# A change to a kernel

A Trainium2 kernel in raw Bass. Each change is traced through the code before it is run; then its result is given, and at the end why.

## The inputs

From the reference program:

~~~python
kernel_name = 'mk_decoder_preln_d2_seqx_r8_85d0f6'
~~~

The reference program's inputs, by name, type and shape:

~~~text
x: float32 [4, 256, 256]
ctx_512: float32 [4, 256, 64]
mask_SxS2_bk1: bool [256, 256]
mask_BxS2_bf0: bool [4, 256]
L0_attn_Wq: float32 [3, 256, 256]
L0_attn_Wk: float32 [3, 256, 256]
L0_attn_Wv: float32 [3, 256, 256]
L0_attn_fc_w: float32 [256, 256]
L0_attn_fc_b: float32 [256]
L0_xattn_W_k: float32 [64, 64]
L0_xattn_b_k: float32 [64]
L0_xattn_ln_gamma: float32 [256]
L0_xattn_ln_beta: float32 [256]
L0_ffn_W_up: float32 [16, 448, 256]
L0_ffn_W_gate: float32 [16, 448, 256]
L0_ffn_W_down: float32 [16, 256, 448]
L0_ffn_gate_inp: float32 [16, 256]
L1_attn_Wq: float32 [256, 256]
L1_attn_Wk: float32 [256, 256]
L1_attn_Wv: float32 [256, 256]
L1_attn_Wb: float32 [256, 16]
L1_attn_bb: float32 [16]
L1_attn_Wo: float32 [256, 256]
L1_xattn_Wq: float32 [64, 64]
L1_xattn_bq: float32 [64]
L1_xattn_Wk: float32 [64, 64]
L1_xattn_bk: float32 [64]
L1_ffn_gate_w: float32 [256, 64]
L1_ffn_gate_proj: float32 [64, 256, 96]
L1_ffn_up_proj: float32 [64, 256, 96]
L1_ffn_down_proj: float32 [64, 96, 256]
~~~

## The kernel

This version passes the check below. Parts that the changes do not touch are left out, as marked.

~~~python
from contextlib import ExitStack
import numpy as np
import concourse.bass as bass
from concourse import mybir
F32 = mybir.dt.float32
F32R = mybir.dt.float32r
BF16 = mybir.dt.bfloat16
F16 = mybir.dt.float16
I32 = mybir.dt.int32
U8 = mybir.dt.uint8
ALU = mybir.AluOpType
ACT = mybir.ActivationFunctionType
AX = mybir.AxisListType
P = 128
B, S, C = 4, 256, 256
TOKENS = B * S
TILES = TOKENS // P
TPB = S // P
# ... lines 19 to 39 left out
        def _(pool):
            for semaphore in k.used:
                pool.sem_clear(semaphore)
# ... lines 43 to 46 left out
    def link(instruction):
        count[0] += 1
        instruction.then_inc(semaphore, 1)
        engine.wait_ge(semaphore, count[0])
    return link
def rsqrt(dve, link, out, v, t):
    link(dve.tensor_scalar(t.bitcast(I32), v.bitcast(I32), 1, None, ALU.logical_shift_right))
    link(dve.tensor_scalar(out.bitcast(I32), t.bitcast(I32), -1.0, float(0x5F3759DF), ALU.mult, ALU.add))
    for _ in range(3):
        link(dve.tensor_tensor(t, out, out, ALU.mult))
        link(dve.tensor_tensor(t, t, v, ALU.mult))
        link(dve.tensor_scalar(t, t, -0.5, 1.5, ALU.mult, ALU.add))
# ... lines 59 to 61 left out
        last = pe.matmul(out, stationary[a], moving[b], start=start and n == 0, stop=stop and n == 2,
                         skip_group_check=True)
    return last
def prologue(nc, k, io, norm):
    ctx = k.ctx
    sb = lambda name, shape, dt: ctx.enter_context(nc.sbuf_tensor(name, shape, dt))
    sem = lambda name: stage_semaphore(nc, k, name)
    with ExitStack() as own:
        tmp = lambda name, shape, dt: own.enter_context(nc.sbuf_tensor(name, shape, dt))
# ... lines 71 to 76 left out
        scores_x = tmp("scores_x_sb", [P, TILES, S], F32)
# ... lines 78 to 88 left out
        with nc.Block() as block:
            @block.sync
            def _(sp):
                sp.dma_start(ctx_t[0:DC, :], io["ctx_t"]).then_inc(loaded_ctx, 16)
                sp.dma_start(k.x[:], io["x"].rearrange("b (t p) c -> p (b t) c", p=P)).then_inc(x_in, 16)
                for tile, w, bias in ((wkv, io["x0_wt"], io["x0_b"]), (wqx, io["x1_wqt"], io["x1_bq"]), (wkx, io["x1_wkt"], io["x1_bk"])):
                    sp.dma_start(tile[0:DC, :], w).then_inc(loaded_ctx, 16)
                    sp.dma_start(tile[DC:DC + 1, :], bias.rearrange("(a n) -> a n", a=1)).then_inc(loaded_ctx, 16)
                for tile, w in ((wq, io["a0_wq"]), (wk, io["a0_wk"]), (wv, io["a0_wv"])):
                    sp.dma_start(tile[:], w.rearrange("h (k p) e -> p h k e", p=P)).then_inc(loaded_w, 16)
                sp.dma_start(fct[:], io["a0_fct"].rearrange("(k p) c -> p k c", p=P)).then_inc(loaded_w, 16)
                sp.wait_ge(high_out, len(jobs))
                sp.dma_start(k.scores_x, scores_x[:]).then_inc(k.scores_x_out, 16)
                sp.wait_ge(k.scores_x_out, 16)
            @block.gpsimd
            def _(pool):
                pool.memset(k.ident[:], 0.0).then_inc(ident_set, 1)
                pool.wait_ge(ident_set, 1)
                pool.affine_select(out=k.ident[:], in_=k.ident[:], compare_op=ALU.not_equal, fill=1.0, base=0,
                                   pattern=[[-1, P]], channel_multiplier=1).then_inc(ident_set, 1)
# ... lines 109 to 145 left out
            def _(act):
                for n, (kind, i) in enumerate(jobs):
                    bank = k.ps[:, n % 8, :]
                    act.wait_ge(product, n + 1)
                    if kind in (KVT, QX, KX):
                        out = {KVT: k.kv_t, QX: q_x, KX: k_x}[kind]
                        act.activation(out[:, i * 512:(i + 1) * 512], bank[0:DC, :], ACT.Copy).then_inc(high_out, 1)
                    elif kind == KV:
                        act.activation(k.kv[:].rearrange("p t d -> p (t d)"), bank, ACT.Copy).then_inc(high_out, 1)
                    elif kind == SC:
                        act.activation(scores_x[:, i * TPB:(i + 1) * TPB, :].rearrange("p t s -> p (t s)"), bank,
                                       ACT.Copy, scale=float(DC) ** -0.5).then_inc(high_out, 1)
                    elif kind == M_:
                        act.activation(k.m_[0][:, i, :, :].rearrange("p a c -> p (a c)"), bank, ACT.Copy,
                                       scale=float(C) ** -0.5).then_inc(high_out, 1)
                    else:
                        act.activation(k.g_[0][:, i, :, :].rearrange("p a c -> p (a c)"), bank, ACT.Copy)\
# ... lines 163 to 165 left out
            def _(dve):
                dve.memset(k.one[:], 1.0)
                dve.memset(ctx_t[DC:DC + 1, :], 1.0).then_inc(ones_set, 1)
                dve.wait_ge(x_in, 16)
                norm.normalise(dve)
                for n in splits:
                    kind, i = jobs[n]
                    dve.wait_ge(high_out, n + 1)
                    half = k.m_ if kind == M_ else k.g_
                    dve.scalar_tensor_tensor(
                        out=half[1][:, i, :, :].rearrange("p a c -> p (a c)"), in0=k.ps[:, n % 8, :],
                        scalar=float(C) ** -0.5 if kind == M_ else 1.0,
                        in1=half[0][:, i, :, :].rearrange("p a c -> p (a c)").bitcast(F32),
                        op0=ALU.mult, op1=ALU.subtract).then_inc(low_out, 1)
                norm.split_low(dve)
# ... lines 181 to 184 left out
class LayerNorm:
    def __init__(self, nc, k, name):
        sem = lambda what: stage_semaphore(nc, k, f"{name}_{what}")
        self.k = k
        self.stats, self.step, self.normed = sem("stats"), sem("step"), sem("normed")
        self.turned, self.high_out, self.low_out = sem("turned"), sem("high"), sem("low")
    def normalise(self, dve):
        k, stats, normed = self.k, self.stats, self.normed
        st, mv, rstd, t = k.ln_stats, k.ln_mv, k.ln_rstd, k.ln_t
        link = make_link(dve, self.step)
# ... lines 195 to 200 left out
        link(dve.tensor_scalar(k.ln_v[:], mv[:, :, 1], LN_EPS, None, ALU.add))
# ... lines 202 to 215 left out
            pe.wait_ge(normed, i + 1)
            if i >= 4:
                pe.wait_ge(low_out, i - 3)
            for c in range(KC):
                last = pe.transpose(k.ps[:, i % 4, c * P:(c + 1) * P], k.xn[:, i, c * P:(c + 1) * P], k.ident[:])
            last.then_inc(turned, 1)
    def split_high(self, act):
        k, turned, high_out = self.k, self.turned, self.high_out
        for i in range(TILES):
            act.wait_ge(turned, i + 1)
# ... lines 226 to 232 stand in the diff
        def _(sp):
            if fetch is not None:
                fetch(sp)
        @block.gpsimd
        def _(pool):
            if prepare is not None:
                prepare(pool)
        @block.vector
        def _(dve):
            norm.normalise(dve)
            norm.split_low(dve)
        @block.tensor
        def _(pe):
# ... lines 246 to 251 stand in the diff
    with ExitStack() as own:
        tmp = lambda name, shape, dt: own.enter_context(nc.sbuf_tensor(name, shape, dt))
        y = [[tmp(f"a0_y{h}{s}", [P, KC, TOKENS], F32R) for s in range(2)] for h in range(AH)]
        e32 = tmp("a0_e32", [P, 2, TPB, S], F32)
        e = [tmp(f"a0_e{s}", [P, 2, TPB, S], F32R) for s in range(2)]
        v32 = tmp("a0_v32", [P, 2, TPB, C], F32)
        v = [tmp(f"a0_v{s}", [P, 2, TPB, C], F32R) for s in range(2)]
        nmax = tmp("a0_nmax", [P, 2, TPB], F32)
        den = tmp("a0_den", [P, 2, TPB], F32)
        rden = tmp("a0_rden", [P, 2, TPB], F32)
# ... lines 262 to 264 left out
        scored, maxed, exped, e_high, e_low = sem("scored"), sem("maxed"), sem("exped"), sem("e_high"), sem("e_low")
        valued, v_done, summed, added, step = sem("valued"), sem("v_done"), sem("summed"), sem("added"), sem("step")
# ... lines 267 to 269 left out
        with nc.Block() as block:
            @block.sync
            def _(sp):
                sp.dma_start(fcb[:], io["a0_fcb"].rearrange("(a n) -> a n", a=1).broadcast_to([P, C])).then_inc(bias_in, 16)
            @block.gpsimd
            def _(pool):
                pool.wait_ge(bias_in, 16)
                for t in range(TILES):
                    last = pool.tensor_tensor(k.x[:, t, :], k.x[:, t, :], fcb[:], ALU.add)
                last.then_inc(biased, 1)
            @block.tensor
            def _(pe):
# ... lines 282 to 305 left out
                for n, (b, h) in enumerate(its):
                    if n >= 2:
                        pe.wait_ge(exped, n - 1)
# ... lines 309 to 330 left out
            def _(act):
                for n, (h, m, half) in enumerate(y_jobs):
                    act.wait_ge(y_product, n + 1)
                    act.activation(y[h][0][:, m, half * 512:(half + 1) * 512], k.ps[:, n % 4, :], ACT.Copy)\
                       .then_inc(y_high, 1)
                for n, (b, h) in enumerate(its):
                    act.wait_ge(maxed, n + 1)
                    if n >= 2:
                        act.wait_ge(e_low, n - 1)
                        act.wait_ge(v_done, n - 1)
                    for m in range(TPB):
                        last = act.activation(e32[:, n % 2, m, :], k.ps[:, 4 + n % 2, m * S:(m + 1) * S], ACT.Exp,
                                              bias=nmax[:, n % 2, m:m + 1], accum_out=den[:, n % 2, m:m + 1])
                    last.then_inc(exped, 1)
                    act.wait_ge(exped, n + 1)
                    if n >= 2:
                        act.wait_ge(summed, n - 1)
                    act.activation(e[0][:, n % 2, :, :], e32[:, n % 2, :, :], ACT.Copy).then_inc(e_high, 1)
            @block.vector
            def _(dve):
                link = make_link(dve, step)
# ... lines 352 to 356 left out
                def add(b):
# ... lines 358 to 361 left out
                    dve.tensor_tensor(xb, k.ps[:, b % 2, :].rearrange("p (t c) -> p t c", t=TPB), xb, ALU.add)\
                       .then_inc(added, 1)
                def maxima(n):
                    dve.wait_ge(scored, n + 1)
                    if n >= 2:
                        dve.wait_ge(exped, n - 1)
# ... lines 368 to 370 left out
                for n, (b, h) in enumerate(its):
                    if n + 1 < len(its):
                        maxima(n + 1)
                    dve.wait_ge(exped, n + 1)
# ... lines 375 to 388 left out
                    if h == 0 and b >= 1:
                        add(b - 1)
                add(B - 1)
def cross0(nc, k, io, weights):
    sem = lambda what: stage_semaphore(nc, k, f"x0_{what}")
    with ExitStack() as own:
        tmp = lambda name, shape, dt: own.enter_context(nc.sbuf_tensor(name, shape, dt))
# ... lines 396 to 403 left out
        loaded, whole, mid_product, mid_out = sem("loaded"), sem("whole"), sem("mid_product"), sem("mid_out")
        sim_product, stats, step, ready, exped, added = (sem("sim_product"), sem("stats"), sem("step"), sem("ready"),
                                                         sem("exped"), sem("added"))
        scale = float(C) ** -0.5
        with nc.Block() as block:
            @block.sync
            def _(sp):
                for tile, row in ((gamma, io["x0_gamma"]), (beta, io["x0_beta"])):
                    sp.dma_start(tile[:], row.rearrange("(a n) -> a n", a=1).broadcast_to([P, S])).then_inc(loaded, 16)
                weights.fetch_first(sp)
            @block.gpsimd
            def _(pool):
                weights.split_first(pool)
            @block.tensor
            def _(pe):
                for b in range(B):
                    pe.wait_ge(whole, b + 1)
                    for c in range(KC):
                        last = pe.matmul(k.ps[0:DC, b, 0:S], k.kv[:, b * TPB + c, :], p32[:, c, b * S:(b + 1) * S],
                                         start=c == 0, stop=c == KC - 1)
                    last.then_inc(mid_product, 1)
                for b in range(B):
                    pe.wait_ge(mid_out, b + 1)
                    for t in range(TPB):
                        tok = b * S + t * P
                        last = pe.matmul(k.ps[:, 4 + b, t * S:(t + 1) * S], mid[:, tok:tok + P],
                                         k.kv_t[:, b * S:(b + 1) * S], start=True, stop=True)
                    last.then_inc(sim_product, 1)
            @block.scalar
            def _(act):
                for b in range(B):
                    act.wait_ge(mid_product, b + 1)
                    act.activation(mid[:, b * S:(b + 1) * S], k.ps[0:DC, b, 0:S], ACT.Copy, scale=scale)\
                       .then_inc(mid_out, 1)
                for t in range(TILES):
                    act.wait_ge(ready, 1)
                    act.activation(sim[:, t, :], sim[:, t, :], ACT.Exp, bias=nmax[:, t:t + 1],
                                   accum_out=den[:, t:t + 1]).then_inc(exped, 1)
            @block.vector
            def _(dve):
                link = make_link(dve, step)
                for b in range(B):
                    tok = slice(b * S, (b + 1) * S)
                    dve.tensor_tensor(p32[:, :, tok], k.xt[0][:, :, tok].bitcast(F32), k.xt[1][:, :, tok].bitcast(F32),
                                      ALU.add).then_inc(whole, 1)
# ... lines 449 to 457 left out
                link(dve.tensor_scalar(k.ln_v[:], k.ln_mv[:, :, 1], 1e-6, None, ALU.add))
# ... lines 459 to 463 left out
                dve.wait_ge(loaded, 32)
                whole_row = lambda row: row[:].rearrange("p (a s) -> p a s", a=1).broadcast_to([P, TILES, S])
                link(dve.tensor_tensor(sim[:], sim[:], whole_row(gamma), ALU.mult))
                link(dve.tensor_tensor(sim[:], sim[:], whole_row(beta), ALU.add))
                dve.tensor_reduce(nmax[:], sim[:], AX.X, ALU.max, negate=True).then_inc(ready, 1)
                for t in range(TILES):
                    dve.wait_ge(exped, t + 1)
                    link(dve.reciprocal(rden[:, t:t + 1], den[:, t:t + 1]))
                    dve.scalar_tensor_tensor(out=k.x[:, t, :], in0=sim[:, t, :], scalar=rden[:, t:t + 1],
                                             in1=k.x[:, t, :], op0=ALU.mult, op1=ALU.add).then_inc(added, 1)
                dve.wait_ge(added, TILES)
def top_weights(dve, link, k, logits, r, chosen, width, top, wait_exp, signal_exp):
    for t in range(TILES):
        last = dve.max(r.top8[:, t, :], logits[:, t, 0:width])
    link(last)
    link(dve.tensor_tensor(r.e[:], logits[:, :, 0:width],
                           r.top8[:, :, 0:1].broadcast_to([P, TILES, width]), ALU.subtract))
# ... lines 481 to 484 left out
        last = dve.match_replace(chosen[:, t, :], r.top8[:, t, :], logits[:, t, :], -r.least)
    link(last)
    link(dve.tensor_tensor(chosen[:, :, 0:width], chosen[:, :, 0:width], logits[:, :, 0:width], ALU.not_equal))
    wait_exp()
    link(dve.tensor_tensor(r.w[:], r.e[:], chosen[:, :, 0:width], ALU.mult))
    link(dve.tensor_reduce(r.sum[:], r.w[:], AX.X, ALU.add))
    link(dve.reciprocal(r.sum[:], r.sum[:]))
    rsum = r.sum[:].rearrange("p (t a) -> p t a", a=1).broadcast_to([P, TILES, width])
# ... lines 493 to 497 left out
class Experts0Weights:
    def __init__(self, nc, k, io, own):
        sem = lambda what: stage_semaphore(nc, k, f"e0_{what}")
        tmp = lambda name, shape, dt: own.enter_context(nc.sbuf_tensor(f"e0_{name}", shape, dt))
        self.k = k
        self.router = io["e0_router"]
        self.sources = (io["e0_gate"], io["e0_up"], io["e0_down"])
# ... lines 505 to 511 left out
    def fetch(self, sp, m, pair):
        sp.dma_start(self.staged[m][:], self.sources[m][pair]).then_inc(self.weights_in[m], 16)
    def split(self, pool, m, i, j):
        pool.wait_ge(self.weights_in[m], 32 * i + 16 * j + 16)
        pool.tensor_tensor(self.w[m][j][0][:], self.staged[m][:], self.k.one[:].broadcast_to([P, HP * C]), ALU.mult)\
# ... lines 517 to 520 left out
    def fetch_first(self, sp):
        sp.dma_start(self.gate_w[:], self.router.rearrange("(k p) e -> p k e", p=P)).then_inc(self.gate_in, 16)
        for m in range(3):
            self.fetch(sp, m, 0)
# ... lines 525 to 528 left out
def experts0(nc, k, io, weights):
    sem = lambda what: stage_semaphore(nc, k, f"e0_{what}")
    with ExitStack() as own:
        tmp = lambda name, shape, dt: own.enter_context(nc.sbuf_tensor(f"e0_{name}", shape, dt))
        gate_w, w, gate_in, w_split = weights.gate_w, weights.w, weights.gate_in, weights.w_split
# ... lines 534 to 541 left out
        gate_split, routed, step = sem("gate_split"), sem("routed"), sem("step")
        shifted, exped = sem("shifted"), sem("exped")
# ... lines 544 to 548 left out
        with nc.Block() as block:
            @block.sync
            def _(sp):
                with sp.Fori(1, PAIRS) as pair:
                    for m in range(3):
                        sp.wait_ge(w_split[m], pair + 1)
                        weights.fetch(sp, m, pair)
            @block.gpsimd
            def _(pool):
                for m in range(3):
                    if m == 2:
                        pool.wait_ge(down_product, 24)
                    weights.split(pool, m, 0, 1)
                with pool.Fori(1, PAIRS // 2) as i:
                    for j in range(2):
                        pool.wait_ge(down_product, 16 * i + 8 * j + 8)
                        for m in range(3):
                            if m == 2:
                                pool.wait_ge(down_product, 16 * i + 8 * j + 16)
                            weights.split(pool, m, i, j)
# ... lines 569 to 609 left out
            def _(act):
                act.wait_ge(shifted, 1)
                act.activation(r.e[:], r.e[:], ACT.Exp).then_inc(exped, 1)
                with act.Fori(0, PAIRS) as pair:
                    for n in range(2 * HP):
                        half, q = n // HP, n % HP
                        act.wait_ge(up_product, 14 * pair + n + 1)
                        act.activation(sg[:, n % 2, :], k.ps[:, 2 * (n % 2), :], ACT.Silu).then_inc(silu_done, 1)
                        act.wait_ge(h_whole, 14 * pair + n + 3)
                        act.activation(h[half][0][:, q, :], h32[:, n % 2, :], ACT.Copy).then_inc(h_high, 1)
            @block.vector
            def _(dve):
# ... lines 622 to 631 left out
                top_weights(dve, link, k, logits, r, chosen, E0, TOP0,
                            lambda: dve.wait_ge(exped, 1), lambda: dve.sem_inc(shifted, 1))
# ... lines 634 to 653 left out
BLOCK = 32
# ... lines 655 to 660 left out
def attention1(nc, k, io):
    sem = lambda what: stage_semaphore(nc, k, f"a1_{what}")
    with ExitStack() as own:
        tmp = lambda name, shape, dt: own.enter_context(nc.sbuf_tensor(f"a1_{name}", shape, dt))
# ... lines 665 to 676 left out
        step, pads, slot_high, slot_done = sem("step"), sem("pads"), sem("slot_high"), sem("slot_done")
        a_turned, scored, maxed, exped = sem("a_turned"), sem("scored"), sem("maxed"), sem("exped")
# ... lines 679 to 694 left out
        with ExitStack() as first:
# ... lines 696 to 703 left out
            def fetch(sp):
                at = 0
                for m in (io["a1_wq"], io["a1_wk"], io["a1_wv"], io["a1_wb"]):
                    n = m.shape[1]
                    sp.dma_start(w32[:, :, at:at + n], m.rearrange("(k p) n -> p k n", p=P)).then_inc(w_in, 16)
                    at += n
                sp.dma_start(tables[:], io["rope"].rearrange("(t p) a d -> p t a d", p=P)).then_inc(w_in, 16)
                sp.dma_start(bb[:], io["a1_bb"].rearrange("(a n) -> a n", a=1).broadcast_to([P, HN])).then_inc(w_in, 16)
                sp.dma_start(wo[:], io["a1_wo"].rearrange("(k p) n -> p k n", p=P)).then_inc(w_in, 16)
            def prepare(pool):
# ... lines 714 to 719 left out
                pool.affine_select(out=identb[:], in_=identb[:], compare_op=ALU.not_equal, fill=1.0, base=0,
                                   pattern=[[-1, P]], channel_multiplier=1).then_inc(const_set, 1)
                for kind, op in ((KK, ALU.is_gt), (QK, ALU.is_ge)):
                    pool.affine_select(out=mask[kind][:], in_=mask[kind][:], compare_op=op, fill=MASKED, base=0,
                                       pattern=[[-1, P]], channel_multiplier=1).then_inc(const_set, 1)
                pool.affine_select(out=not_first[:], in_=not_first[:], compare_op=ALU.is_gt, fill=0.0, base=0,
                                   pattern=[[P, TPB]], channel_multiplier=1).then_inc(const_set, 1)
                pool.affine_select(out=inv, in_=inv, compare_op=ALU.not_equal, fill=1.0, base=0,
                                   pattern=[[1, BLOCK], [-1, BLOCK]], channel_multiplier=0).then_inc(const_set, 1)
                pool.wait_ge(w_in, 16 * 7)
                pool.tensor_tensor(w[0][:], w32[:], k.one[:].rearrange("p (a c) -> p a c", a=1)
                                   .broadcast_to([P, KC, NW + VB]), ALU.mult).then_inc(w_split, 1)
# ... lines 732 to 734 left out
            with nc.Block() as block:
                @block.gpsimd
                def _(pool):
                    for t in range(TILES):
                        pool.wait_ge(rope_b, t + 1)
                        pool.tensor_tensor(qk[:, t, :, :, :].rearrange("p a h d -> p (a h) d"), ra[:, t % 2, :, :],
                                           rb[:, t % 2, :, :], ALU.add).then_inc(rotated, 1)
                @block.tensor
                def _(pe):
                    pe.wait_ge(w_split, 2)
                    for t in range(TILES):
                        if t >= 2:
                            pe.wait_ge(rope_b, t - 1)
                            pe.wait_ge(v_out, t - 1)
                        for at, n, bank in ((0, NW, 0), (NW, VB, 1)):
                            for c in range(KC):
                                last = split_matmul(pe, k.ps[:, 2 * (t % 2) + bank, 0:n],
                                                    [x[:, c, t * P:(t + 1) * P] for x in k.xt],
                                                    [x[:, c, at:at + n] for x in w], start=c == 0, stop=c == KC - 1)
                        last.then_inc(projected, 1)
                @block.scalar
                def _(act):
                    for t in range(TILES):
                        act.wait_ge(projected, t + 1)
                        act.activation(v[:, t, :, :].rearrange("p h d -> p (h d)"),
                                       k.ps[:, 2 * (t % 2) + 1, 0:HN * HD], ACT.Copy)
                        act.activation(beta[:, t, :], k.ps[:, 2 * (t % 2) + 1, HN * HD:VB], ACT.Copy).then_inc(v_out, 1)
                @block.vector
                def _(dve):
                    for t in range(TILES):
                        x = k.ps[:, 2 * (t % 2), :].rearrange("p (h d) -> p h d", d=HD)
                        table = lambda n, a, z: tables[:, t % TPB, n:n + 1, a:z].broadcast_to([P, 2 * HN, z - a])
                        dve.wait_ge(projected, t + 1)
                        if t >= 2:
                            dve.wait_ge(rotated, t - 1)
                        dve.tensor_tensor(ra[:, t % 2, :, :], x, table(0, 0, HD), ALU.mult)
                        dve.tensor_tensor(rb[:, t % 2, :, 0:8], x[:, :, 8:16], table(1, 0, 8), ALU.mult)
                        dve.tensor_tensor(rb[:, t % 2, :, 8:16], x[:, :, 0:8], table(1, 8, 16), ALU.mult)\
                           .then_inc(rope_b, 1)
                    dve.wait_ge(v_out, TILES)
                    dve.tensor_tensor(beta[:], beta[:], bb[:].rearrange("p (a h) -> p a h", a=1).broadcast_to([P, TILES, HN]),
                                      ALU.add)
# ... lines 777 to 809 left out
        with nc.Block() as block:
            @block.gpsimd
            def _(pool):
# ... lines 813 to 819 left out
                def diagonal(b, n):
                    at, kind, head = pair_of(b, n)
                    pool.wait_ge(exped, at + 1)
# ... lines 823 to 873 left out
            def _(pe):
                def turn_slots(b, f):
                    t, type_, part = f // 6, f // 2 % 3, f % 2
# ... lines 877 to 887 left out
                def scores(b, n):
                    at, kind, head = pair_of(b, n)
                    if at >= 2:
                        pe.wait_ge(exped, at - 1)
# ... lines 892 to 908 left out
                def turn_e(b, n):
                    at, kind, head = pair_of(b, n)
                    pe.wait_ge(exped, at + 1)
# ... lines 912 to 992 left out
                for it in range(B + 2):
# ... lines 994 to 997 left out
                    for n in range(PAIRS1):
# ... lines 999 to 1001 left out
                        if front < B:
                            scores(front, n)
# ... lines 1004 to 1018 left out
            def _(act):
                def slots_high(b, t, type_):
# ... lines 1021 to 1024 left out
                    act.activation(out.bitcast(F32R), qk[:, TPB * b + t, min(type_, 1), :, :]
                                   .rearrange("p h (a d) -> p h a d", a=1).broadcast_to([P, HN, 2, HD]),
                                   ACT.Copy).then_inc(slot_high, 1)
                def exps(b, n):
# ... lines 1029 to 1041 left out
                    last.then_inc(exped, 1)
                def out_e(b, n):
# ... lines 1044 to 1048 left out
                    for i in range(2):
                        act.wait_ge(e_turned, 2 * at + i + 1)
                        act.activation(et[kind][b % 2][:, head + i, :], k.ps[:, 4 + i, 0:E1COLS], ACT.Copy)\
                           .then_inc(et_out, 1)
                def out_slots(b, f):
                    t, type_, part = f // 6, f // 2 % 3, f % 2
# ... lines 1055 to 1057 left out
                    act.activation(lt[type_][:, 4 * part:4 * part + 4, t * P:(t + 1) * P],
                                   k.ps[:, 4 + f % 2, :].rearrange("p (g c) -> p g c", g=4), ACT.Copy)\
# ... lines 1060 to 1063 left out
                for it in range(B + 2):
# ... lines 1065 to 1070 left out
                    for n in range(PAIRS1):
                        if done >= 0 and n == OUT_DEN:
                            act.wait_ge(den_turned, done + 1)
                            act.activation(ot[:].rearrange("p c s -> p (c s)"), k.ps[:, 6, :], ACT.Copy).then_inc(den_out, 1)
# ... lines 1075 to 1082 left out
                        if n == 10:
# ... lines 1084 to 1086 left out
                            act.activation(s_turned[:], k.ps[0:HN * TPB, 7, 0:P], ACT.Copy).then_inc(s_out, 1)
# ... lines 1088 to 1090 left out
            def _(dve):
                link = make_link(dve, step)
                dve.wait_ge(u_zeroed, 1)
                def out_slots(b, f):
                    t, type_, part = f // 6, f // 2 % 3, f % 2
# ... lines 1096 to 1098 left out
                    dve.tensor_copy(lt[type_][:, 4 * part:4 * part + 4, t * P:(t + 1) * P],
# ... lines 1100 to 1107 left out
                def factors(b):
                    dve.wait_ge(exped, PAIRS1 * b + HN // 2)
# ... lines 1110 to 1113 left out
                    dve.tensor_tensor(s, s, not_first[:].rearrange("p (a t) -> p a t", a=1).broadcast_to([P, HN, TPB]),
# ... lines 1115 to 1119 left out
                def invert(b, steps):
                    for kind, a, z in steps:
# ... lines 1122 to 1126 left out
                        if kind == "D":
                            terms = prod[:, 0:2 * a * a].rearrange("p (g c j) -> p g c j", g=2, c=a)
                            left = inv_d[:, :, 0:a, 0:a]
                            right = l_d[:, :, a:a + 1, 0:a].broadcast_to([P, 2, a, a])
                            to, negate = inv_d[:, :, 0:a, a], True
                        elif kind == "W":
                            terms = prod[:, 0:n * HB * (HB - a)].rearrange("p (c j k) -> p c j k", c=n, j=HB)
                            left = inv[:, a:z, a:HB].rearrange("p c (o k) -> p c o k", o=1).broadcast_to([P, n, HB, HB - a])
                            right = blk[:, HB:BLOCK, a:HB].rearrange("p (o j) k -> p o j k", o=1)\
                                .broadcast_to([P, n, HB, HB - a])
                            to, negate = wt[:, a:z, :], False
                        else:
                            terms = prod[:, 0:HB * n * z].rearrange("p (c i j) -> p c i j", c=HB, i=n)
                            left = wt[:, :, 0:z].rearrange("p c (o j) -> p c o j", o=1).broadcast_to([P, HB, n, z])
                            right = inv[:, HB:HB + z, HB + a:HB + z].rearrange("p (o j) i -> p o i j", o=1)\
                                .broadcast_to([P, HB, n, z])
                            to, negate = inv[:, 0:HB, HB + a:HB + z], True
                        link(dve.tensor_tensor(terms, left, right, ALU.mult))
                        last = dve.tensor_reduce(to, terms, AX.X, ALU.add, negate=negate)
# ... lines 1146 to 1149 left out
                def right_side(b, s):
# ... lines 1151 to 1155 left out
                    f = srow[rows, b, :, t:t + 1].broadcast_to([BLOCK, HN, HD])
# ... lines 1157 to 1167 left out
                def invert_den(b):
# ... lines 1169 to 1171 left out
                    for t in range(TPB):
                        last = dve.tensor_copy(
                            ot[:, :, t * P:(t + 1) * P].rearrange("p c (h d) -> p c h d", h=8),
                            rden[:, :, t:t + 1].rearrange("p (c h) o -> p c h o", c=KC).broadcast_to([P, KC, 8, HD]))
# ... lines 1176 to 1181 left out
                def add(b):
                    dve.wait_ge(wo_product, b + 1)
                    xb = k.x[:, TPB * b:TPB * (b + 1), :]
                    dve.tensor_tensor(xb, k.ps[:, 7, :].rearrange("p (t c) -> p t c", t=TPB), xb, ALU.add).then_inc(added, 1)
                for it in range(B + 2):
# ... lines 1187 to 1192 left out
                    for n in range(PAIRS1):
# ... lines 1194 to 1203 left out
                        if done >= 0 and n == ADD:
                            add(done)
                        if front < B and n == 9:
                            factors(front)
                        if front < B and n in OWN:
                            invert(front, OWN[n])
                        if 0 <= back < B and n in BEFORE:
                            invert(back, BEFORE[n])
def cross1(nc, k, io, weights):
    sem = lambda what: stage_semaphore(nc, k, f"x1_{what}")
    with ExitStack() as own:
        tmp = lambda name, shape, dt: own.enter_context(nc.sbuf_tensor(f"x1_{name}", shape, dt))
# ... lines 1216 to 1233 stand in the diff
            @block.scalar
            def _(act):
                for t in range(TILES):
                    act.wait_ge(ready, t // TPB + 1)
                    act.activation(scores[:, t, :], scores[:, t, :], ACT.Exp, bias=nmax[:, t:t + 1]).then_inc(exped, 1)
# ... lines 1239 to 1249 stand in the diff
                    link(dve.scalar_tensor_tensor(out=scores[:, tiles, :], in0=masked[:, tiles, :], scalar=MASKED,
                                                  in1=scores[:, tiles, :], op0=ALU.mult, op1=ALU.add))
                    dve.tensor_reduce(nmax[:, tiles], scores[:, tiles, :], AX.X, ALU.max, negate=True).then_inc(ready, 1)
                for t in range(TILES):
                    dve.wait_ge(exped, t + 1)
                    link(dve.scalar_tensor_tensor(out=scores[:, t, :], in0=masked[:, t, :], scalar=0.5, in1=scores[:, t, :],
                                                  op0=ALU.is_lt, op1=ALU.mult, accum_out=den[:, t:t + 1]))
                    link(dve.reciprocal(den[:, t:t + 1], den[:, t:t + 1]))
                    last = dve.scalar_tensor_tensor(out=k.x[:, t, :], in0=scores[:, t, :], scalar=den[:, t:t + 1],
                                                    in1=k.x[:, t, :], op0=ALU.mult, op1=ALU.add)
                link(last)
E1, H1, TOP1 = 64, 96, 8
CHUNKS = E1 * H1 // P
WCOLS = 2 * C + C
RING = 4
class Experts1Weights:
    def __init__(self, nc, k, io, own):
        sem = lambda what: stage_semaphore(nc, k, f"e1_{what}")
        tmp = lambda name, shape, dt: own.enter_context(nc.sbuf_tensor(f"e1_{name}", shape, dt))
        self.k, self.router, self.source = k, io["e1_router"], io["e1_w"]
        self.gate_w = tmp("gate_w", [P, KC, E1], F32)
        self.gate_s = [tmp(f"gate_s{s}", [P, KC, E1], F32R) for s in range(2)]
        self.spread = tmp("spread", [P, CHUNKS * P], F16)
        self.staged = tmp("staged", [P, RING, WCOLS], F32)
        self.w = tmp("wb", [P, RING, WCOLS], BF16)
        self.gate_in, self.gate_split, self.spread_set = sem("gate_in"), sem("gate_split"), sem("spread_set")
        self.weights_in = [sem(f"weights_in{j}") for j in range(RING)]
        self.cast_done = sem("cast_done")
    def fetch(self, sp, i, j):
        sp.dma_start(self.staged[:, j, :], self.source[RING * i + j]).then_inc(self.weights_in[j], 16)
    def cast(self, pool, j):
        pool.tensor_tensor(self.w[:, j, :], self.staged[:, j, :], self.k.one[:].broadcast_to([P, WCOLS]), ALU.mult)\
            .then_inc(self.cast_done, 1)
    def fetch_first(self, sp):
# ... lines 1284 to 1302 stand in the diff
        pool.wait_ge(self.gate_split, 1)
        pool.tensor_tensor(self.gate_s[1][:], self.gate_w[:], self.gate_s[0][:].bitcast(F32), ALU.subtract)\
            .then_inc(self.gate_split, 1)
        pool.sem_inc(self.cast_done, RING)
        for j in range(RING):
            pool.wait_ge(self.weights_in[j], 16)
            self.cast(pool, j)
def experts1(nc, k, io, out, weights):
    sem = lambda what: stage_semaphore(nc, k, f"e1_{what}")
    with ExitStack() as own:
        tmp = lambda name, shape, dt: own.enter_context(nc.sbuf_tensor(f"e1_{name}", shape, dt))
        w, gate_s, spread, cast_done, weights_in = (weights.w, weights.gate_s, weights.spread, weights.cast_done,
                                                    weights.weights_in)
        logits = tmp("logits", [P, TILES, E1], F32)
        chosen = tmp("chosen", [P, TILES, E1], F32)
        r = Routing(top8=tmp("top8", [P, TILES, 8], F32), e=tmp("e", [P, TILES, E1], F32),
                    w=tmp("w", [P, TILES, E1], F32), sum=tmp("sum", [P, TILES], F32), least=-3.0e38)
        w_high = tmp("w_high", [P, TILES, E1], F16)
        w_both = tmp("w_both", [P, TILES, 2 * E1], F32)
# ... lines 1322 to 1327 left out
        routed, step, shifted, exped = sem("routed"), sem("step"), sem("shifted"), sem("exped")
# ... lines 1329 to 1335 left out
        with nc.Block() as block:
            @block.sync
            def _(sp):
                with sp.Fori(1, CHUNKS // RING) as i:
                    for j in range(RING):
                        sp.wait_ge(cast_done, RING * i + j + 1)
                        weights.fetch(sp, i, j)
                for t in range(TILES):
                    sp.wait_ge(rounded, t + 1)
                    sp.dma_start(out[t // TPB, (t % TPB) * P:(t % TPB + 1) * P, :], k.x[:, t, :]).then_inc(stored, 16)
                sp.wait_ge(stored, 16 * TILES)
            @block.gpsimd
            def _(pool):
                with pool.Fori(1, CHUNKS // RING) as i:
                    for j in range(RING):
                        pool.wait_ge(weights_in[j], 16 * i + 16)
                        pool.wait_ge(down_done, RING * i + j + 2)
                        weights.cast(pool, j)
            @block.tensor
            def _(pe):
                pe.sem_inc(down_done, 4)
                for t in range(TILES):
                    for c in range(KC):
                        last = split_matmul(pe, k.ps[:, 0, t * E1:(t + 1) * E1],
# ... lines 1360 to 1376 left out
                with pe.Fori(0, CHUNKS // RING) as i:
                    for j in range(RING):
                        n = RING * i + j
                        pe.wait_ge(cast_done, n + RING + 1)
                        for half in range(2):
# ... lines 1382 to 1389 left out
                            pe.matmul(ring(1), spread[:, bass.ds(n * P, P)], w_turned[:, tok], start=True, stop=True)\
# ... lines 1391 to 1398 left out
                pe.wait_ge(h_done, 2 * CHUNKS + 2)
                down(RING - 1, 1)
            @block.scalar
            def _(act):
                act.sem_inc(silu_done, 1)
                act.wait_ge(shifted, 1)
                act.activation(r.e[:], r.e[:], ACT.Exp).then_inc(exped, 1)
                act.wait_ge(w_turn, 1)
                for n in range(2):
                    act.activation(w_turned[:, n * 512:(n + 1) * 512], k.ps[:, 1 + n, :], ACT.Copy).then_inc(w_out, 1)
                with act.Fori(0, CHUNKS // RING) as i:
                    for j in range(RING):
                        for half in range(2):
                            n = 2 * j + half
                            act.wait_ge(g_product, 2 * RING * i + n + 1)
                            act.wait_ge(sw_done, 2 * RING * i + n)
                            act.activation(sg[:, half, :], k.ps[:, (3 * n) % 4, :], ACT.Silu).then_inc(silu_done, 1)
            @block.vector
            def _(dve):
                link = make_link(dve, step)
# ... lines 1419 to 1421 left out
                dve.tensor_tensor(xb[:], k.xt[0][:].bitcast(F32), k.xt[1][:].bitcast(F32), ALU.add).then_inc(x_cast, 1)
                dve.wait_ge(routed, 1)
                link(dve.tensor_copy(logits[:], k.ps[:, 0, :].rearrange("p (t e) -> p t e", t=TILES)))
                top_weights(dve, link, k, logits, r, chosen, E1, TOP1,
                            lambda: dve.wait_ge(exped, 1), lambda: dve.sem_inc(shifted, 1))
                link(dve.tensor_copy(w_high[:], r.w[:]))
                dve.tensor_copy(w_both[:, :, 0:E1], w_high[:])
                dve.tensor_tensor(w_both[:, :, E1:2 * E1], r.w[:], w_high[:], ALU.subtract).then_inc(w_ready, 1)
                with dve.Fori(0, CHUNKS // RING) as i:
# ... lines 1431 to 1444 left out
                dve.wait_ge(down_done, 4 + CHUNKS + 1)
                for t in range(TILES):
                    link(dve.tensor_copy(ob[:, t, :], k.ps[:, 4 + t // 2, (t % 2) * C:(t % 2 + 1) * C]))
                    dve.tensor_tensor(k.x[:, t, :], k.x[:, t, :], ob[:, t, :], ALU.add).then_inc(rounded, 1)
def build_program(nc, io, out, upto=99):
    with ExitStack() as ctx:
# ... lines 1451 to 1455 left out
        k.one = sb("one", [P, 1], F32)
# ... lines 1457 to 1461 left out
        k.scores_x = nc.dram_tensor("scores_x", (P, TILES, S), F32, kind="Internal").ap()
        k.scores_x_out = ctx.enter_context(nc.semaphore("scores_x_out"))
        with ExitStack() as early:
# ... lines 1465 to 1468 left out
            with ExitStack() as first:
# ... lines 1470 to 1472 left out
                prologue(nc, k, io, LayerNorm(nc, k, "ln0"))
                if upto >= 1:
                    attention0(nc, k, io)
            if upto >= 2:
                release_semaphores(nc, k)
                layernorm(nc, k, "ln1")
                weights0 = Experts0Weights(nc, k, io, early)
                cross0(nc, k, io, weights0)
            if upto >= 3:
                layernorm(nc, k, "ln2")
                experts0(nc, k, io, weights0)
        if upto >= 4:
            release_semaphores(nc, k)
            attention1(nc, k, io)
        if upto >= 5:
# ... lines 1488 to 1494 stand in the diff
                    layernorm(nc, k, "ln5")
                    experts1(nc, k, io, out, weights1)
        if upto < 6:
            stored = ctx.enter_context(nc.semaphore("stored"))
            with nc.Block() as block:
                @block.sync
                def _(sp):
                    sp.dma_start(out.rearrange("b (t p) c -> p (b t) c", p=P), k.x[:]).then_inc(stored, 16)
                    sp.wait_ge(stored, 16)
def expert_pairs(w, down=False):
# ... lines 1505 to 1509 left out
def expert_chunks(gate, up, down):
    inward = lambda w: w.transpose(1, 0, 2).reshape(KC, P, CHUNKS, P).transpose(2, 1, 0, 3).reshape(CHUNKS, P, C)
    return np.ascontiguousarray(np.concatenate([inward(gate), inward(up), down.reshape(CHUNKS, P, C)], axis=2))
def rope_tables():
    half = HD // 2
# ... lines 1515 to 1519 left out
def laid_out(a):
    t = lambda name, *axes: np.ascontiguousarray(np.transpose(np.asarray(a[name]), axes))
    whole = lambda name: np.ascontiguousarray(np.asarray(a[name]))
    return {
# ... lines 1524 to 1534 left out
        "x1_mask": whole("mask_SxS2_bk1"), "x1_pad": whole("mask_BxS2_bf0"),
# ... lines 1536 to 1542 left out
def kernel(**inputs):
# ... lines 1544 to 1547 left out
    io = {
        name: nc.dram_tensor(f"in_{name}", a.shape, mybir.dt.from_np(a.dtype), kind="ExternalInput").ap()
        for name, a in arrays.items()}
    out = nc.dram_tensor("out", (B, S, C), F32, kind="ExternalOutput").ap()
    build_program(nc, io, out)
    r = _run(nc, [{f"in_{name}": a for name, a in arrays.items()}], core_ids=[0])
    return r.results[0]["out"]
~~~

## The check

Each version is built for the chip and then run in the instruction-level simulator with its race detector on. The run must end, and the outputs must be finite and agree with the reference within bounds. A version can fail by a data race, a semaphore race, a deadlock, NaN or inf, wrong values, a read of memory that it has not written, or a refusal by the build. The simulator fills memory that was never written with NaN and refuses most reads of bytes that still belong to an earlier tile.

## Change 1, to the kernel above

~~~diff
--- before.py
+++ after.py
@@ -226,7 +226,7 @@
             act.activation(k.xt[0][:, :, i * P:(i + 1) * P],
                            k.ps[:, i % 4, 0:KC * P].rearrange("p (a c) -> p a c", a=KC), ACT.Copy)\
                .then_inc(high_out, 1)
-def layernorm(nc, k, name, fetch=None, prepare=None):
+def layernorm(nc, k, name, fetch=None, prepare=None, convert=None):
     norm = LayerNorm(nc, k, name)
     with nc.Block() as block:
         @block.sync
@@ -246,6 +246,8 @@
             norm.turn(pe)
         @block.scalar
         def _(act):
+            if convert is not None:
+                convert(act)
             norm.split_high(act)
 def attention0(nc, k, io):
     sem = lambda what: stage_semaphore(nc, k, f"a0_{what}")
@@ -1216,18 +1218,31 @@
         scores = tmp("scores", [P, TILES, S], F32)
         query_mask = tmp("query_mask", [P, TPB, S], U8)
         key_mask = tmp("key_mask", [P, B, S], U8)
+        query_32 = tmp("query_32", [P, TPB, S], F32)
+        key_32 = tmp("key_32", [P, B, S], F32)
         masked = tmp("masked", [P, TILES, S], F32)
         nmax = tmp("nmax", [P, TILES], F32)
         den = tmp("den", [P, TILES], F32)
-        loaded, step, ready, exped = sem("loaded"), sem("step"), sem("ready"), sem("exped")
+        loaded, step, ready, exped, mask_set = sem("loaded"), sem("step"), sem("ready"), sem("exped"), sem("mask_set")
+        mask_in, mask_cast = sem("mask_in"), sem("mask_cast")
+        def fetch(sp):
+            sp.dma_start(query_mask[:], io["x1_mask"].rearrange("(t p) s -> p t s", p=P)).then_inc(mask_in, 16)
+            sp.dma_start(key_mask[:], io["x1_pad"].rearrange("(a b) s -> a b s", a=1).broadcast_to([P, B, S]))\
+              .then_inc(mask_in, 16)
+            sp.dma_start(scores[:], k.scores_x).then_inc(loaded, 16)
+            weights.fetch_first(sp)
+        def prepare(pool):
+            weights.clear_spread(pool)
+            pool.wait_ge(mask_cast, 2)
+            for b in range(B):
+                pool.tensor_tensor(masked[:, TPB * b:TPB * (b + 1), :], query_32[:],
+                                   key_32[:, b:b + 1, :].broadcast_to([P, TPB, S]), ALU.add).then_inc(mask_set, 1)
+        def convert(act):
+            act.wait_ge(mask_in, 32)
+            act.activation(query_32[:], query_mask[:], ACT.Copy).then_inc(mask_cast, 1)
+            act.activation(key_32[:], key_mask[:], ACT.Copy).then_inc(mask_cast, 1)
+        layernorm(nc, k, "ln4", fetch, prepare, convert)
         with nc.Block() as block:
-            @block.sync
-            def _(sp):
-                sp.dma_start(scores[:], k.scores_x).then_inc(loaded, 16)
-                sp.dma_start(query_mask[:], io["x1_mask"].rearrange("(t p) s -> p t s", p=P)).then_inc(loaded, 16)
-                sp.dma_start(key_mask[:], io["x1_pad"].rearrange("(a b) s -> a b s", a=1).broadcast_to([P, B, S]))\
-                  .then_inc(loaded, 16)
-                weights.fetch_first(sp)
             @block.gpsimd
             def _(pool):
                 weights.prepare(pool)
@@ -1239,11 +1254,8 @@
             @block.vector
             def _(dve):
                 link = make_link(dve, step)
-                dve.wait_ge(loaded, 48)
-                for b in range(B):
-                    last = dve.tensor_tensor(masked[:, TPB * b:TPB * (b + 1), :], query_mask[:],
-                                             key_mask[:, b:b + 1, :].broadcast_to([P, TPB, S]), ALU.max)
-                link(last)
+                dve.wait_ge(loaded, 16)
+                dve.wait_ge(mask_set, B)
                 for b in range(B):
                     tiles = slice(TPB * b, TPB * (b + 1))
                     link(dve.tensor_tensor(scores[:, tiles, :], scores[:, tiles, :], k.xn[:, tiles, :], ALU.mult))
@@ -1284,19 +1296,14 @@
         sp.dma_start(self.gate_w[:], self.router.rearrange("(k p) e -> p k e", p=P)).then_inc(self.gate_in, 16)
         for j in range(RING):
             self.fetch(sp, 0, j)
+    def clear_spread(self, pool):
+        pool.memset(self.spread[:], 0.0).then_inc(self.spread_set, 1)
     def prepare(self, pool):
-        spread = self.spread
-        pool.memset(spread[:], 1.0).then_inc(self.spread_set, 1)
         pool.wait_ge(self.spread_set, 1)
-        n = 1
         for half in range(2):
-            part = spread[half * E1:(half + 1) * E1, :]
-            for base, sign in ((0, 1), (H1 - 1, -1)):
-                pool.affine_select(out=part, in_=part, compare_op=ALU.is_ge, fill=0.0, base=base,
-                                   pattern=[[sign, CHUNKS * P]], channel_multiplier=-sign * H1)\
-                    .then_inc(self.spread_set, 1)
-                n += 1
-                pool.wait_ge(self.spread_set, n)
+            part = self.spread[half * E1:(half + 1) * E1, :].rearrange("p (e r) -> p e r", e=E1)
+            pool.affine_select(out=part, in_=part, compare_op=ALU.not_equal, fill=1.0, base=0,
+                               pattern=[[-1, E1], [0, H1]], channel_multiplier=1).then_inc(self.spread_set, 1)
         pool.wait_ge(self.gate_in, 16)
         pool.tensor_tensor(self.gate_s[0][:], self.gate_w[:], self.k.one[:].rearrange("p (a c) -> p a c", a=1)
                            .broadcast_to([P, KC, E1]), ALU.mult).then_inc(self.gate_split, 1)
@@ -1488,7 +1495,6 @@
             with ExitStack() as late:
                 norm_tensors(nc, k, late)
                 release_semaphores(nc, k)
-                layernorm(nc, k, "ln4")
                 weights1 = Experts1Weights(nc, k, io, late)
                 cross1(nc, k, io, weights1)
                 if upto >= 6:
~~~

### Trace

1. Hunks in order.
- `layernorm` gains `convert`.
- `convert(act)` runs on ACT ahead of `norm.split_high(act)`.
- `cross1`: new F32 tiles `query_32` [128, 2, 256] and `key_32` [128, 4, 256]; new semaphores `mask_set`, `mask_in`, `mask_cast`. The DMAs move into `fetch`, the mask merge moves to Pool as an add, and `layernorm(..."ln4"...)` is called here. The SP section of cross1's block goes.
- DVE of cross1: waits become `loaded` 16 and `mask_set` 4; the U8 max and its `link` go.
- `clear_spread` zeroes `spread`; `prepare` has two selects on a [64, 64, 96] view and no wait after either; `spread_set` total changes.
- `build_program`: the ln4 call is removed.

2. Mask load and cast. Both mask DMAs add 16 to `mask_in`, and ACT runs `act.wait_ge(mask_in, 32)`. That is the full count of both, so both have landed. `loaded` now has one DMA and `dve.wait_ge(loaded, 16)` matches it. ACT copies U8 to F32 from SBUF to SBUF at equal shapes; the Trainium skill does not say whether an activation reads U8, so a refusal here stays a small open risk. The neighbour `split_high` writes `k.xt[0]` from `k.ps`, which neither cast touches.

3. Can the ln4 block hang? SP waits on nothing in `fetch`. ACT waits on the DMAs, then on `turned` from PE. Pool waits on `mask_cast` 2, which ACT gives before `split_high`. ACT never waits on Pool, so no cycle forms.

4. Pool merge. `pool.wait_ge(mask_cast, 2)` needs both casts. Trip b=0 writes `masked[:, 0:2]` from `key_32[:, 0:1]`; b=2 writes 4:6; b=3 writes 6:8. The slices are disjoint, all operands are F32 in SBUF, and `mask_set` ends at 4. `dve.wait_ge(mask_set, B)` needs all four, which takes over from the removed `link(last)`.

5. Does add in place of max change values? For masks of 0 and 1, `masked` becomes 0, 1 or 2. The line `scalar=MASKED ... op0=ALU.mult, op1=ALU.add` gives 2·MASKED where both masks are set. `op0=ALU.is_lt` with 0.5 zeroes both 1 and 2. A row with an unmasked key keeps its maximum on that key. A row with every key masked has `den` 0 under either merge. The value of MASKED is left out, so an overflow of 2·MASKED in fp32 cannot be tested.

6. The early DMAs. They now run beside ln4. `scores`, the masks, `gate_w` and `staged` are allocated before the block, and ln4 works on `k.x`, `k.xn`, `k.xt` and `k.ps`. `k.scores_x` was completed by `sp.wait_ge(k.scores_x_out, 16)` in the prologue. The removed SP section held no waits. `pool.wait_ge(self.gate_in, 16)` and `pool.wait_ge(self.weights_in[j], 16)` still guard the readers. Growth is 2048 + 4096 bytes per partition; the total cannot be formed.

7. Values of `spread`. CHUNKS = 64·96/128 = 48, so a row has 6144 = 64·96 columns, and the rearrange with e=64 gives r=96. The old selects kept 1.0 where col − 96p ≥ 0 and 95 − col + 96p ≥ 0, with p counted from the start of the half. The new index is p − e, and fill 1.0 lands where it is 0, as with `ident`. For p=0 that is columns 0..95, for p=31 it is 2976..3071, for p=63 it is 6048..6143: the old ranges. Everywhere else the 0.0 from `clear_spread` stays. `pool.wait_ge(self.spread_set, 1)` orders both selects after the memset, and the halves cover partitions 0..63 and 64..127, so they need no order between them.

8. Count on `spread_set`. Old total: 1 + 4 = 5, and Pool itself waited up to 5. New total: 1 + 2 = 3. Does a consumer still wait for 5? The diff leaves `experts1` untouched, and it unpacks `weights.w, weights.gate_s, weights.spread, weights.cast_done, weights.weights_in` without `spread_set`. PE lines 1360 to 1376 and 1382 to 1389 are left out. No printed line waits on `spread_set` outside `prepare`.

9. What orders the selects before the PE read `spread[:, bass.ds(n * P, P)]`? The old `pool.wait_ge(self.spread_set, n)` is gone. The printed PE guard is `pe.wait_ge(cast_done, n + RING + 1)`. For n=0 it needs 5: the `sem_inc` of 4 plus the first cast. For n=3 it needs 8; for n=47 it needs 52 = 4 + 48. The first cast is a Pool instruction issued after both selects. The Trainium skill, GPSIMD Engine Reference, states that each core finishes its share of one instruction before it starts the next, and that an instruction completes only when all eight cores are done. Its warning concerns a Pool reader of another core's partitions; here the reader is PE, waiting on a completion increment. So `cast_done` 5 means that every core has passed both selects. Pool also runs `pool.wait_ge(self.gate_split, 1)` on an instruction issued after the selects, before any cast. That wait closes the suspicion on the printed lines.

10. Does `pool.sem_inc(self.cast_done, RING)` lose an order? It follows the `gate_split` wait as before. Its four counts alone release no printed read of `spread`, since PE needs 5. SP's `sp.wait_ge(cast_done, RING * i + j + 1)` starts at 5 for i=1, j=0 and ends at 48 for i=11, j=3, below the total of 52.

11. Neighbours on Pool. The memset of `spread` is followed by the `masked` adds, which touch other tiles. The selects are followed by the write of `gate_s[0]` from `gate_w` and `k.one`, again other tiles. `norm_tensors` and `release_semaphores` still run before ln4, and the three new semaphores come from `stage_semaphore` after the release.

12. Weighing. No fault is certain on the printed lines. The possible ones, in the order met: a build refusal on space, on the U8 activation or on the zero-step select pattern; an overflow of 2·MASKED; a race report on `spread` now that Pool no longer waits on its selects; an unseen wait for `spread_set` 5. The riskiest new access is the PE read of `spread`, closed by `pe.wait_ge(cast_done, n + RING + 1)` behind `pool.wait_ge(self.gate_split, 1)`. The forecast is a pass.

Verdict before the run: it passes the check (chance of passing: 66 in 100).

### Result

The version failed with a data race.

~~~text
RaceCondition: Serialization hazard (Pool instruction with Q7 core 0 reading SBUF partitions 64-79 then Pool instruction with Q7 core 4 reading SBUF partitions 64-79): the earlier instruction is Pool instruction #377 and engine Pool is only synchronized with Pool instructions through #375 when the current instruction issues; two Q7 cores both reading, or both writing, the same 16 SBUF partitions at the same time can corrupt data and hang the Pool engine (seen on trn2 hardware). Make the Pool engine wait for the earlier instruction's completion before it issues the current one.
Earlier instruction:
I-8970 :  PL TensorScalarAffineSelect out=[dt.float16@e1_spread_set+393216:[[6144, 64], [1, 6144]]] in=[R[Pool_val_1065353216_8971], dt.float16@e1_spread_set+393216:[[6144, 64], [1, 6144]]] base=0 pattern=[[-1, 64], [0, 96]] channel_multiplier=1 compare_op=AluOpType.not_equal fill_value=nan  update:S[e1_spread_set]++1
Current instruction:
I-8974 :  PL TensorTensor wait:S[e1_gate_in]>=16 out=[dt.float32r@e1_gate_s0_set:[[128, 128], [1, 128]]] in=[dt.float32@e1_gate_w_set:[[128, 128], [1, 128]], dt.float32@one_set:[[1, 128], [0, 2], [0, 64]]] op=AluOpType.mult  update:S[e1_gate_split]++1
~~~

## Trying a fix

The earlier instruction, Pool #377, is the second `affine_select`: its offset 393216 is 64 rows of 6144. Pool counts cores from the operand's start partition, so core 0 serves partitions 64-79. The current instruction is the `gate_s[0]` multiply, starting at partition 0, where core 4 serves 64-79. It waits only for `gate_in`, a DMA count, and Pool is synchronized through #375. Different tiles do not help, since the hazard is two cores on the same partitions. The change set it off by deleting `pool.wait_ge(self.spread_set, n)` after each select. The repair must supply Pool's wait for the second select: 1 from the memset plus 2 is 3. One wait after the loop suffices, since the selects use cores 0-3 on disjoint partitions. The other printed Pool operands of this change start at partition 0.

~~~diff
--- before.py
+++ after.py
@@ -1305,4 +1305,5 @@
             pool.affine_select(out=part, in_=part, compare_op=ALU.not_equal, fill=1.0, base=0,
                                pattern=[[-1, E1], [0, H1]], channel_multiplier=1).then_inc(self.spread_set, 1)
+        pool.wait_ge(self.spread_set, 3)
         pool.wait_ge(self.gate_in, 16)
         pool.tensor_tensor(self.gate_s[0][:], self.gate_w[:], self.k.one[:].rearrange("p (a c) -> p a c", a=1)
~~~

The count of 3 is reached only when the memset and both selects have completed, so the multiply cannot overlap core 0's work on partitions 64-79. Nothing later must run for those increments, so the wait cannot hang, and it adds no space or increment. The open risks are values: the zero-step select pattern and the doubled `MASKED`, neither shown to be right by the failed run. The message's halt may also hide a later fault. A pass is likely. Chance of passing: 88 in 100.

The patched version passed the check.

The run confirms that the single wait for 3 closes the reported hazard and that no later fault was hidden behind it in the simulator; the patched version was not run on a chip. The patch cures the fault, since Pool waits for real completion counts before the multiply. It gives up only the overlap of the selects with the Pool instructions after them. The zero-step select and the add of the masks stay as the change wrote them.

## Why change 1 failed

The deciding rule comes from the message: two Q7 cores may not both read, or both write, the same 16 partitions at once, whatever tensors the two instructions name. Before the change `pool.wait_ge(self.spread_set, n)` followed every select, the last at 5, so the write of `gate_s[0]` issued after all of them had completed. The message says such overlap can corrupt data and hang Pool on trn2; this kernel on a chip is not run.

The trace in hindsight. Step 11 went wrong: "The selects are followed by the write of `gate_s[0]` from `gate_w` and `k.one`, again other tiles." It assumed that different tensors need no order on Pool, and it never compared partition ranges. The printed code showed a select starting at partition 64, a 128-partition instruction next, and the removed `pool.wait_ge(self.spread_set, n)` as the only wait on a Pool completion between them.

Step 9 saw that wait go but tested only the PE reader, and set aside the warning that consecutive Pool instructions are no barrier between cores. Step 12 therefore named the wrong riskiest access; its "race report on `spread`" named no pair. Its "No fault is certain on the printed lines" was false, since the two overlapping instructions and the missing wait are printed.

The counts hold on recount: 5 and 3, 48 and 52, 2048 + 4096 bytes. The other risks named (space, the U8 activation, the select pattern, 2·MASKED, an unseen wait for 5) stand unchanged in the patched version, which passed the simulator check.

To carry over. When a change removes a Pool self-wait, compare the partitions of the Pool compute instructions before it with those of the ones after it, even when the tensors differ, and count the cores from each operand's start partition. Where, within one Block, two different cores would both read, or both write, the same 16 partitions, check that a wait on the earlier instruction's completion or an explicit drain still stands between them.
